# A change to a kernel

A Trainium2 kernel in Tile. Each change is traced through the code before it is run; then its result is given, and at the end why.

## The reference

~~~python
import numpy as np
import jax
import jax.numpy as jnp
def _softmax(x, axis=-1):
    return jax.nn.softmax(x, axis=axis)
def _gelu(x):
    return jax.nn.gelu(x, approximate=True)
def _silu(x):
    return jax.nn.silu(x)
def _sigmoid(x):
    return jax.nn.sigmoid(x)
def _layernorm(x, axis=-1, eps=1e-5):
    m = jnp.mean(x, axis=axis, keepdims=True)
    v = jnp.var(x, axis=axis, keepdims=True)
    return (x - m) / jnp.sqrt(v + eps)
def _scatter_add(tgt, idx, src, axis=0):
    return tgt.at[idx].add(src)
def _segment_sum(src, seg, n):
    return jax.ops.segment_sum(src, seg, n)
kernel_name = 'mk_rec_standalone_d1_rec_d1349f'
def setup_inputs(seed: int = 0):
    np.random.seed(seed)
    _w = jnp.asarray
    def _rec_inputs():
        import jax
        import jax.numpy as jnp
        _rk = jax.random.key(seed)
        r_inputs = 7.22013e-05 + 1.00017 * jax.random.normal(jax.random.fold_in(_rk, 1), (1024, 32, 128), jnp.float32)
        return r_inputs
    r_inputs = _rec_inputs()
    def _L0_rec_setup():
        import jax, jax.numpy as jnp
        import numpy as np
        import itertools
        FIELD_SIZE = 32
        EMBED_SIZE = 128
        _pairs = np.array(list(itertools.combinations(range(FIELD_SIZE), 2)), dtype=np.int32)
        I_IDX = jnp.asarray(_pairs[:, 0])
        J_IDX = jnp.asarray(_pairs[:, 1])
        key = jax.random.key(seed)
        k1, k2 = jax.random.split(key)
        B = 2048
        P = FIELD_SIZE * (FIELD_SIZE - 1) // 2
        inputs = jax.random.normal(k1, (B, FIELD_SIZE, EMBED_SIZE), dtype=jnp.float32)
        W = jax.random.normal(k2, (P, EMBED_SIZE, EMBED_SIZE), dtype=jnp.float32) * (1.0 / np.sqrt(EMBED_SIZE))
        return {'inputs': inputs, 'W': W}
    _L0_rec_all = _L0_rec_setup()
    _L0_rec_in = {k: v for k, v in _L0_rec_all.items() if k in ('W', )}
    del _L0_rec_all
    return {
        "r_inputs": r_inputs,
        "L0_rec_W": _L0_rec_in["W"],
    }
def reference(r_inputs, L0_rec_W):
    import jax
    import jax.numpy as jnp
    def _L0_rec_ref(inputs, W):
        import jax, jax.numpy as jnp
        import numpy as np
        import itertools
        FIELD_SIZE = 32
        EMBED_SIZE = 128
        _pairs = np.array(list(itertools.combinations(range(FIELD_SIZE), 2)), dtype=np.int32)
        I_IDX = jnp.asarray(_pairs[:, 0])
        J_IDX = jnp.asarray(_pairs[:, 1])
        v_i = inputs[:, I_IDX, :]
        v_j = inputs[:, J_IDX, :]
        transformed = jnp.einsum('bpd,ped->bpe', v_i, W)
        return transformed * v_j
    y = _L0_rec_ref(r_inputs, L0_rec_W)
    return y
~~~

## The kernel

This version passes the check below.

~~~python
from contextlib import ExitStack
import concourse.bass as bass
import concourse.tile as tile
from concourse import mybir
from concourse._compat import with_exitstack
F32 = mybir.dt.float32
F32R = mybir.dt.float32r
ALU = mybir.AluOpType
P = 128
NF = 32
NQ = NF * (NF - 1) // 2
BT = 1024
HB = 512
WC = 2
WL = 8
OG = 4
EPS = 2.0**-12
NATIVE = 5
SHARED = 16
XDLAG = 10
LAG = 3
WB = 3
WLEAD = 12
XAFTER = 54
XLEAD = 5
XG = 4
NE = 14
ROWS = 8 * NE
WAPART = tuple(range(12, 62, 2))
BACK = 3
XAT = (313, 219, 141, 52)
OWAIT = 20
SLAG = 2
def _pairs():
    return [(i, j) for i in range(NF - 2, -1, -1) for j in range(i + 1, NF)]
@with_exitstack
def kernel_body(
    ctx: ExitStack,
    tc: tile.TileContext,
    xt: bass.AP,
    wt: bass.AP,
    out: bass.AP,
):
    nc = tc.nc
    pairs = _pairs()
    nchunk = NQ // WC
    xpool = ctx.enter_context(tc.tile_pool(name="x", bufs=1))
    spool = ctx.enter_context(tc.tile_pool(name="xs", bufs=2))
    rpool = ctx.enter_context(tc.tile_pool(name="wr", bufs=WB))
    wpool = ctx.enter_context(tc.tile_pool(name="ws", bufs=4))
    opool = ctx.enter_context(tc.tile_pool(name="o", bufs=1))
    ppool = ctx.enter_context(tc.tile_pool(name="ps", bufs=8, space=bass.MemoryType.PSUM))
    x_sb = {}
    def load_x(f, pieces=1, eng=None):
        if f == 0:
            t = rpool.tile([P, WL, P], F32, tag="w", name="x_0").rearrange("p q e -> p (q e)")
        else:
            t = xpool.tile([P, BT], F32, tag=f"x{f}", name=f"x_{f}")
        s = BT // pieces
        for k in range(pieces):
            (eng or nc.sync).dma_start(out=t[:, k * s : (k + 1) * s], in_=xt[f, :, k * s : (k + 1) * s])
        x_sb[f] = t
    w_raw = {}
    mark = xpool.tile([32, 16], F32, tag="mark", name="mark")
    def move_on(k):
        nc.gpsimd.dma_start(out=mark[: 2 * k], in_=xt[0, : 2 * k, :16].rearrange("(b a) n -> a b n", a=k))
    def load_apart(dst, src):
        nc.gpsimd.dma_start(out=dst[:ROWS], in_=src[:ROWS].rearrange("(b a) m n -> a b m n", a=NE))
        nc.sync.dma_start(out=dst[ROWS:], in_=src[ROWS:])
    def load_group(k):
        t = xpool.tile([P, XG, BT], F32, tag=f"g{k}", name=f"x_g{k}")
        f = XG * k + 1
        nc.sync.dma_start(out=t, in_=xt[f : f + XG].rearrange("m d b -> (m d b)").rearrange("(d m b) -> d m b", m=XG, b=BT))
        for m in range(XG):
            x_sb[f + m] = t[:, m, :]
    def load_w(c, splits=(0, WL), eng=nc.sync):
        w_raw[c] = rpool.tile([P, WL, P], F32, tag="w", name=f"w_{c}")
        if c in WAPART:
            load_apart(w_raw[c], wt[c])
            return
        for a, b in zip(splits, splits[1:]):
            eng.dma_start(out=w_raw[c][:, a:b, :], in_=wt[c, :, a:b, :])
    w_s = {}
    def split_w(c, u):
        k = c * WC % WL
        raw = w_raw[c * WC // WL][:, k : k + WC, :].rearrange("p q e -> p (q e)")
        h, l, d = [wpool.tile([P, WC * P], F32R, tag=t, name=f"{t}_{c}") for t in ("wh", "wl", "wd")]
        nc.scalar.mul(h, raw, 1.0 - 2.0**-13)
        nc.gpsimd.tensor_tensor(l, raw, h.bitcast(F32), ALU.subtract)
        nc.gpsimd.tensor_scalar(d, h.bitcast(F32), EPS, 1.0, ALU.mult, ALU.mult)
        nc.gpsimd.tensor_tensor(d, l.bitcast(F32), d.bitcast(F32), ALU.subtract)
        w_s[c] = (h, l, d)
    x_s = {}
    later = []
    def split_x(f, a, u):
        if a == 0:
            x_s[f] = [spool.tile([P, BT], F32R, tag=t, name=f"{t}_{f}") for t in ("xh", "xl", "xd")]
        s = slice(a, a + HB)
        h, l, d = [t[:, s] for t in x_s[f]]
        nc.scalar.mul(h, x_sb[f][:, s], 1.0 - 2.0**-13)
        nc.gpsimd.tensor_tensor(l, x_sb[f][:, s], h.bitcast(F32), ALU.subtract)
        nc.gpsimd.tensor_scalar(l, l.bitcast(F32), 1.0 / EPS, 1.0, ALU.mult, ALU.mult)
        if f > NF - 2 - NATIVE - SHARED:
            later.append((min(u + XDLAG, 2 * first_q[f] + LAG - 1), d, h.bitcast(F32), l.bitcast(F32)))
        else:
            nc.gpsimd.tensor_tensor(d, h.bitcast(F32), l.bitcast(F32), ALU.subtract)
    nq0 = NATIVE * (NATIVE + 1) // 2
    c0 = nq0 // WC
    first_q = {i: q for q, (i, j) in reversed(list(enumerate(pairs)))}
    todo = []
    for c in range(c0, nchunk):
        todo.append(((c - 3) * WC + 1, max(c * WC, nq0), lambda u, c=c: split_w(c, u)))
    for i in range(NF - 2 - NATIVE, -1, -1):
        for a in range(0, BT, HB):
            todo.append((first_q[i + 1] + 1 if i < NF - 3 - NATIVE else 2, first_q[i], lambda u, i=i, a=a: split_x(i, a, u)))
    todo.sort(key=lambda t: t[1])
    load_w(0, (0, 1, WL), nc.sync)
    load_x(NF - 2, pieces=2, eng=nc.scalar)
    load_x(NF - 1, pieces=2, eng=nc.scalar)
    load_x(NF - 3)
    load_x(NF - 4)
    load_w(1, eng=nc.sync)
    for f in range(NF - 5, NF - 4 - XLEAD, -1):
        load_x(f)
    load_w(2, eng=nc.sync)
    w_at = {}
    for c in range(WB, -(-NQ // WL)):
        free = (c - WB + 1) * WL if (c - WB) * WL < nq0 else 0
        early = 0 if XAFTER < c <= XAFTER + WB else WLEAD - 6
        w_at[max(c * WL - 3 * WC - 5 - early, free)] = c
    x_at = XAFTER * WL - 11
    assert x_at not in w_at and len(w_at) == NQ // WL - WB
    w_q = {c: q for q, c in w_at.items()}
    back = []
    ngroup = NF // XG // 2
    group_at = {q: k for k, q in enumerate(XAT)}
    assert all(q < first_q[XG * k + XG + 1] for q, k in group_at.items())
    until = {f"g{k}": q - OWAIT for q, k in group_at.items()}
    used = {t: n - 9 for n, t in enumerate(("s0", "s1", "s2", *sorted(until, reverse=True)))}
    def out_tile(g):
        t = min((t for t in used if (g + 1) * OG <= until.get(t, NQ + OG)), key=used.get)
        used[t] = g
        pool = xpool if t in until else opool
        return pool.tile([P, OG, BT], F32, tag=t, name=f"ot_{g}")
    ctx.enter_context(tc.manual_schedule())
    po, ots, stores = {}, {}, []
    def first(u):
        q, h = divmod(u, 2)
        i, c = pairs[q][0], q // WC
        r = slice(q % WC * P, (q % WC + 1) * P)
        s = slice(h * HB, (h + 1) * HB)
        po[u] = ppool.tile([P, HB], F32, tag="po", name=f"po_{u}")
        if q < nq0:
            nc.tensor.matmul(po[u], w_raw[q // WL][:, q % WL, :], x_sb[i][:, s], start=True, stop=True)
        else:
            for t in (0, 1):
                nc.tensor.matmul(po[u], w_s[c][t][:, r], x_s[i][t][:, s], start=t == 0, stop=t == 1)
            nc.scalar.mul(po[u], po[u], 1.0 + EPS)
    def second(u):
        q, h = divmod(u, 2)
        i, j = pairs[q]
        r = slice(q % WC * P, (q % WC + 1) * P)
        s = slice(h * HB, (h + 1) * HB)
        if q >= nq0:
            nc.tensor.matmul(
                po[u], w_s[q // WC][2][:, r], x_s[i][2][:, s], start=False, stop=True, skip_group_check=True
            )
        g, k = divmod(q, OG)
        if k == 0 and h == 0:
            ots[g] = out_tile(g)
        nc.vector.tensor_tensor(ots[g][:, k, s], po.pop(u), x_sb[j][:, s], ALU.mult)
        if q >= NQ - 2:
            stores.append((u + SLAG, out[g, :, k, s], ots[g][:, k, s]))
        elif g == 0 or q >= NQ - OG:
            if h == 1:
                stores.append((u + SLAG, out[g, :, k], ots[g][:, k]))
        elif k == OG - 1 and h == 1:
            stores.append((u + SLAG, out[g], ots[g]))
    for u in range(2 * NQ + LAG + SLAG):
        q = u // 2
        if u < 2 * NQ:
            i, j = pairs[q]
            if u % 2 == 0 and j == i + 1 and XG * ngroup < i - 2 - XLEAD:
                load_x(i - 2 - XLEAD)
            first(u)
            if u == 2 * nq0:
                move_on(5)
            if u % 2 == 0 and q in group_at:
                load_group(group_at[q])
            if u % 2 == 1 and q in w_at:
                load_w(w_at[q])
                if w_at[q] in WAPART:
                    back.append(q + BACK)
            if u % 2 == 0 and q in back:
                move_on(16 - NE if q < w_q[WAPART[-1]] else 13)
            if u == 2 * x_at + 1:
                load_x(0)
        if LAG <= u < 2 * NQ + LAG:
            second(u - LAG)
        while stores and stores[0][0] <= u - LAG:
            nc.scalar.dma_start(*stores.pop(0)[1:])
        if u % 2 == 1:
            ready = [t for t in todo if t[0] <= q]
            if ready:
                ready[0][2](u)
                todo.remove(ready[0])
        while later and later[0][0] <= u:
            nc.vector.tensor_tensor(*later.pop(0)[1:], ALU.subtract)
    assert not todo and not later and not stores
def kernel(**inputs):
    import numpy as _np
    import concourse.bacc as _bacc
    from concourse.bass_utils import run_bass_kernel_spmd as _run
    perm = _np.array([i * (2 * NF - 1 - i) // 2 + j - i - 1 for i, j in _pairs()])
    x = _np.asarray(inputs["r_inputs"])
    w = _np.asarray(inputs["L0_rec_W"])
    xt = _np.ascontiguousarray(x.transpose(1, 2, 0))
    for f in range(1, XG * 4, XG):
        xt[f : f + XG] = xt[f : f + XG].transpose(1, 0, 2).copy().reshape(XG, P, BT)
    wt = _np.ascontiguousarray(w[perm].reshape(NQ // WL, WL, P, P).transpose(0, 3, 1, 2))
    for c in WAPART:
        wt[c, :ROWS] = wt[c, :ROWS].reshape(NE, 8, WL, P).transpose(1, 0, 2, 3).reshape(ROWS, WL, P).copy()
    nc = _bacc.Bacc("TRN2", target_bir_lowering=False, num_devices=1, dynamic_dma_scratch_size=2048)
    arrays, args = {}, []
    for name, a in (("xt", xt), ("wt", wt)):
        arrays[f"in_{name}_dram"] = a
        args.append(nc.dram_tensor(f"in_{name}_dram", a.shape, mybir.dt.from_np(a.dtype), kind="ExternalInput").ap())
    args.append(nc.dram_tensor("out_0_dram", (-(-NQ // OG), P, OG, BT), F32, kind="ExternalOutput").ap())
    with tile.TileContext(nc) as tc:
        kernel_body(tc, *args)
    r = _run(nc, [arrays], core_ids=[0])
    got = r.results[0]["out_0_dram"]
    y = _np.empty((BT, NQ, P), _np.float32)
    y[:, perm, :] = got.transpose(3, 0, 2, 1).reshape(BT, -1, P)[:, :NQ]
    return y
~~~

## The check

Each version is built for the chip and then run in the instruction-level simulator with its race detector on. The run must end, and the outputs must be finite and agree with the reference within bounds. A version can fail by a data race, a semaphore race, a deadlock, NaN or inf, wrong values, a read of memory that it has not written, or a refusal by the build. The simulator fills memory that was never written with NaN and refuses most reads of bytes that still belong to an earlier tile. Tile gives a tile its slot at its first write; tiles of one tag take their slots in the order in which the code first writes them, while other ready work may be reordered; a deadlock over slots is found when the kernel is built.

## Change 1, to the kernel above

~~~diff
--- before.py
+++ after.py
@@ -80,7 +80,7 @@
             return
         for a, b in zip(splits, splits[1:]):
             eng.dma_start(out=w_raw[c][:, a:b, :], in_=wt[c, :, a:b, :])
-    w_s = {}
+    w_s, spent = {}, []
     def split_w(c, u):
         k = c * WC % WL
         raw = w_raw[c * WC // WL][:, k : k + WC, :].rearrange("p q e -> p (q e)")
@@ -90,6 +90,8 @@
         nc.gpsimd.tensor_scalar(d, h.bitcast(F32), EPS, 1.0, ALU.mult, ALU.mult)
         nc.gpsimd.tensor_tensor(d, l.bitcast(F32), d.bitcast(F32), ALU.subtract)
         w_s[c] = (h, l, d)
+        if (c + 1) * WC % WL == 0:
+            spent.append(c * WC // WL)
     x_s = {}
     later = []
     def split_x(f, a, u):
@@ -127,11 +129,12 @@
     for c in range(WB, -(-NQ // WL)):
         free = (c - WB + 1) * WL if (c - WB) * WL < nq0 else 0
         early = 0 if XAFTER < c <= XAFTER + WB else WLEAD - 6
-        w_at[max(c * WL - 3 * WC - 5 - early, free)] = c
+        if c not in WAPART:
+            w_at[max(c * WL - 3 * WC - 5 - early, free)] = c
     x_at = XAFTER * WL - 11
-    assert x_at not in w_at and len(w_at) == NQ // WL - WB
-    w_q = {c: q for q, c in w_at.items()}
+    assert x_at not in w_at and len(w_at) == NQ // WL - WB - len(WAPART)
     back = []
+    w_next = list(WAPART)
     ngroup = NF // XG // 2
     group_at = {q: k for k, q in enumerate(XAT)}
     assert all(q < first_q[XG * k + XG + 1] for q, k in group_at.items())
@@ -189,10 +192,8 @@
                 load_group(group_at[q])
             if u % 2 == 1 and q in w_at:
                 load_w(w_at[q])
-                if w_at[q] in WAPART:
-                    back.append(q + BACK)
             if u % 2 == 0 and q in back:
-                move_on(16 - NE if q < w_q[WAPART[-1]] else 13)
+                move_on(16 - NE if w_next else 13)
             if u == 2 * x_at + 1:
                 load_x(0)
         if LAG <= u < 2 * NQ + LAG:
@@ -204,6 +205,9 @@
             if ready:
                 ready[0][2](u)
                 todo.remove(ready[0])
+        if w_next and (XAFTER if w_next[0] == XAFTER + 2 else w_next[0] - WB) in spent:
+            load_w(w_next.pop(0))
+            back.append(q + BACK)
         while later and later[0][0] <= u:
             nc.vector.tensor_tensor(*later.pop(0)[1:], ALU.subtract)
     assert not todo and not later and not stores
~~~

### Trace

1. The hunks, in order.
- `w_s, spent = {}, []`: a Python list joins `w_s`.
- `split_w` appends group `c * WC // WL` once a group's fourth chunk is split.
- `w_at` drops every `c` in `WAPART`; the assert becomes `NQ // WL - WB - len(WAPART)`; `w_q` goes; `w_next = list(WAPART)` arrives.
- The `back.append` under `w_at` goes, and `move_on` picks its size by `w_next`.
- A new block after the todo step loads `w_next[0]` (tag "w", 3 slots; DMAs on gpsimd and sync) and appends `q + BACK`.

2. Names and the build-time assert. `w_q` was read only in the replaced `move_on` line. `spent` exists before `split_w` is called. `WAPART` is 12, 14, ..., 60, which is 25 entries. The remaining `w_at` values are 3..11 (9) and odd 13..61 (25), so 34. The assert wants 62 - 3 - 25 = 34. The odd keys are 8c-17, except 429 for c=55 and 445 for c=57; c=3 and c=4 give 8 and 16. No keys collide, and `x_at` = 421 is not among them.

3. When does a group become spent? Chunk `c` is ready at q = 2c-5 with key 2c, and one todo runs per odd u, so one per q. Group k ends with chunk 4k+3, ready at q = 8k+1 and required by 8k+6, where its first matmul reads `w_s`. The split schedule is unchanged by the diff, so that bound still holds. An even group c in `WAPART` other than 56 therefore loads at a q from 8c-23 to 8c-18, rather than at 8c-17.

4. First trip, c=12. The condition is 9 in `spent`. Chunk 39 is ready at q=73 and due by 78. `w_11` was loaded at 71 and `w_13` comes at 87. Tag order 11, 12, 13 stays. The slot needed is `w_9`'s, whose last readers are the `nc.scalar.mul` and `nc.gpsimd.tensor_tensor` of chunk 39, both written just before the new load. Group 12's first split, chunk 48, is ready at 91, so `w_raw[12]` exists by then.

5. Middle trip, c=30. Group 27 is spent between 217 and 222. `w_29` loads at 215, `w_31` at 231. Same order, with a released slot. The odd load `w_31` needs `w_28`, spent by 230. That closes too.

6. Could the x_0 tile, which shares tag "w", break this? `w_53` is at 407 and `w_54` follows once 51 is spent, at 409..414. `load_x(0)` is at 421, by which time 52 is spent (chunk 211, ready 417, due by 422). At 421 it must already be done or wait on a nearby split. Walking the todo list: the two i=1 x splits are ready at 407 with key 435 and fill q=408 and 410, chunks take the odd q, so chunk 211 runs at 417. `w_55` at 429 uses `w_53`, whose chunk 215 runs at 425.

7. c=56 has the special condition, 54 in `spent`. Chunk 219 runs at 433, after `w_55` at 429. At that point x_0 and `w_55` are live and `w_54` has just been released. `w_56` gets that slot. With the ordinary condition (53, at 425) it would have come before `w_55`; the expression prevents that.

8. c=58 uses 55 in `spent`. Is `w_57`, fixed at 445, still earlier? The i=0 x splits are ready at 436 with key 465. The sequence is q=436 x(0,0), 437 chunk 221, 438 x(0,512), 439 chunk 222, 441 chunk 223. Group 55 is spent at q=441, so `w_58` is written four q before `w_57`. The order of first writes is reversed from the passing version: `w_56`, `w_58`, `w_57`, `w_59`, `w_60`, `w_61`.

9. Does the reversal starve anything? x_0 is never a `j` and is read only by its two splits, so it is released after q=438. At 441 the free slots are x_0's and `w_55`'s, with `w_56` live. `w_58` takes one and `w_57` at 445 takes the other. `w_57`'s first split is chunk 228, ready at 451, so its load precedes the read. `w_59` at 455 needs a slot: group 56 ended with chunk 227 at 449.

10. `w_60` loads when 57 is spent: chunk 231 at q=457. Live tiles are `w_58` and `w_59`; `w_57`'s slot is free. If slots were instead handed out by strict rotation, `w_60` would fall on `w_58`'s slot, and its gpsimd DMA would stand ahead of the gpsimd splits of group 58: a cycle. The allocator is described as taking slots from a free pool at the first write, so it picks the released `w_57` slot. `w_61` at 471 takes `w_58`'s slot, whose chunk 235 runs at 465. No cycle follows under that rule.

11. Overwrite hazards on a reused slot. `load_apart` writes rows 0..111 from gpsimd and 112..127 from sync. It now directly follows the last split. The gpsimd DMA could start before the subtract ahead of it has finished, since issue is not completion, and the ScalarE read is on another engine. Both readers of `raw` are ordinary tile accesses, so Tile's release makes both DMAs wait for them. Tile emits that wait. The readers need only operations written earlier, so the gpsimd wait ends. `l` and `d` are separate tiles.

12. `move_on`. Loads come at odd u and append q+3; the check is at even u for q+3, always later. For `w_58` the call is at 444 with `w_next` = [60], giving 2; for `w_60` it is at 460 with the list empty, giving 13, so `mark[:26]` fits in 32 rows. Calls at 436 and 444 do not meet another apart load. Writes to `mark` repeat, and Tile orders them as before. Shapes are unchanged. The closest apart loads are now 433 and 441, with a `move_on` between. The Trainium skill warns of too many descriptors for the carveout on the Pool queue; per-DMA counts are not altered here, and the printed lines show no new overflow.

13. The end. `w_next` is emptied at 457, so `w_next and ...` guards the index afterwards. All 62 groups are loaded exactly once, with the same host layout and the same `load_apart` branch. Arithmetic is untouched.

14. Weighing. No operand, value or space changes. The riskiest new access is the early write of `w_58` at q=441, ahead of `w_57`, followed by `w_60` at 457. It closes by `(XAFTER if w_next[0] == XAFTER + 2 else w_next[0] - WB) in spent` together with allocation from free slots. The residual risk is a slot deadlock if allocation rotated. The forecast is a pass.

Verdict before the run: it passes the check (chance of passing: 80 in 100).

### Result

The version passed the check. It also gave the right result on a Trainium2 chip.

## Why change 1 passed

A near version deadlocked:

~~~text
DeadlockException: Deadlock detected!
Tile w_56_7363 (needed by I-7365, InstDMACopy from kernel.py::70) is waiting for a slot of tag 'w' of pool 'wr' (bufs=3); all of that tag's slots are held by w_54_7004, w_55_7297, x_0_7167.
If the tiles on a line above must be live at the same time, raise bufs= for their tag or give some of them another tag.
  line 232, in kernel: with tile.TileContext(nc) as tc:
~~~

From that version to this one:

~~~diff
--- before.py
+++ after.py
@@ -22,5 +22,4 @@
 WB = 3
 WLEAD = 12
-WSOON = 4
 XAFTER = 54
 XLEAD = 5
@@ -82,5 +81,5 @@
         for a, b in zip(splits, splits[1:]):
             eng.dma_start(out=w_raw[c][:, a:b, :], in_=wt[c, :, a:b, :])
-    w_s = {}
+    w_s, spent = {}, []
     def split_w(c, u):
         k = c * WC % WL
@@ -92,4 +91,6 @@
         nc.gpsimd.tensor_tensor(d, l.bitcast(F32), d.bitcast(F32), ALU.subtract)
         w_s[c] = (h, l, d)
+        if (c + 1) * WC % WL == 0:
+            spent.append(c * WC // WL)
     x_s = {}
     later = []
@@ -129,11 +130,10 @@
         free = (c - WB + 1) * WL if (c - WB) * WL < nq0 else 0
         early = 0 if XAFTER < c <= XAFTER + WB else WLEAD - 6
-        if c in WAPART:
-            early += WSOON
-        w_at[max(c * WL - 3 * WC - 5 - early, free)] = c
+        if c not in WAPART:
+            w_at[max(c * WL - 3 * WC - 5 - early, free)] = c
     x_at = XAFTER * WL - 11
-    assert x_at not in w_at and len(w_at) == NQ // WL - WB
-    w_q = {c: q for q, c in w_at.items()}
+    assert x_at not in w_at and len(w_at) == NQ // WL - WB - len(WAPART)
     back = []
+    w_next = list(WAPART)
     ngroup = NF // XG // 2
     group_at = {q: k for k, q in enumerate(XAT)}
@@ -193,8 +193,6 @@
             if u % 2 == 1 and q in w_at:
                 load_w(w_at[q])
-                if w_at[q] in WAPART:
-                    back.append(q + BACK)
             if u % 2 == 0 and q in back:
-                move_on(16 - NE if q < w_q[WAPART[-1]] else 13)
+                move_on(16 - NE if w_next else 13)
             if u == 2 * x_at + 1:
                 load_x(0)
@@ -208,4 +206,7 @@
                 ready[0][2](u)
                 todo.remove(ready[0])
+        if w_next and (XAFTER if w_next[0] == XAFTER + 2 else w_next[0] - WB) in spent:
+            load_w(w_next.pop(0))
+            back.append(q + BACK)
         while later and later[0][0] <= u:
             nc.vector.tensor_tensor(*later.pop(0)[1:], ALU.subtract)
~~~

The tight place is `w_56`. Near `XAFTER`, x_0 takes one of the three "w" slots from q=421 until its splits at 436 and 438, so only two are left for w tiles. `w_55` takes the one freed by `w_53` at 429. `w_56` then needs `w_54`'s slot, whose last readers belong to chunk 219, split at q=433.

In the near version `early += WSOON` gives c=56 the key 448 - 11 - 4 = 433. At u=867 `load_w(w_at[q])` stands before the todo step `ready[0][2](u)`, so the load of `w_56` is written ahead of chunk 219's split. The message lists `w_54`, `w_55` and `x_0` as holders, exactly that state. The message names line 70, which by count is the `nc.sync.dma_start` in `load_apart`; the load waits for a release that needs splits written later.

This version keeps the same q=433, but the load follows the todo step and asks for `XAFTER` in `spent`, filled only at the end of `split_w`. The choice `XAFTER if w_next[0] == XAFTER + 2` accounts for x_0's slot. The other groups in `WAPART` wait for group c-3, and each finds a slot whose readers are already written. The deciding rules are that a slot is given at first write, as the stated checker rules say, that it is released after its accessors, and that under this kernel's `tc.manual_schedule()` each engine issues in the order written, so that a gpsimd DMA waiting for its slot holds up the gpsimd splits written after it.

The trace in hindsight. Step 7 decided it: `w_56` comes after chunk 219 at q=433, with x_0 and `w_55` live, and the message shows those same tiles blocking when the order is the other way.

The recount agrees: 34 entries in `w_at`, x_0 splits at 436 and 438, `w_58` at 441 before `w_57` at 445, `w_59` at 455, `w_60` at 457.

Step 10 left one doubt, a cycle "if slots were instead handed out by strict rotation"; that was a guess about the allocator. The successful build settles that this order, with `w_58` ahead of `w_57`, causes no slot deadlock. Step 14's claim that `w_58` is the riskiest load is not tested by the near version, which failed at `w_56`.

To carry over. When a load into a rotating tag is moved earlier, count the live tiles at its first write, including a foreign tile that borrows the tag. Then check, where `tc.manual_schedule()` fixes the order, within the same loop trip, that the last reader of the tile giving up its slot is written before the load.
